# Splitting the layer stage's row gather between the GpSimd queue and SP, with a reworked index prefetch

A Trainium2 kernel in raw Bass, reviewed for correctness before it was run.

## The reference

~~~python
import numpy as np
import jax
import jax.numpy as jnp
def _softmax(x, axis=-1):
    return jax.nn.softmax(x, axis=axis)
def _gelu(x):
    return jax.nn.gelu(x, approximate=True)
def _silu(x):
    return jax.nn.silu(x)
def _sigmoid(x):
    return jax.nn.sigmoid(x)
def _layernorm(x, axis=-1, eps=1e-05):
    m = jnp.mean(x, axis=axis, keepdims=True)
    v = jnp.var(x, axis=axis, keepdims=True)
    return (x - m) / jnp.sqrt(v + eps)
def _scatter_add(tgt, idx, src, axis=0):
    return tgt.at[idx].add(src)
def _segment_sum(src, seg, n):
    return jax.ops.segment_sum(src, seg, n)
kernel_name = 'mk_gnn_resnorm_d2_gnn_r8_6d0a05'
def setup_inputs(seed: int=0):
    np.random.seed(seed)
    _w = jnp.asarray
    def _rec_inputs():
        import jax
        import jax.numpy as jnp
        _gk = jax.random.key(seed)
        x = -0.000202 + 1 * jax.random.normal(jax.random.fold_in(_gk, 1), (50000, 16), jnp.float32)
        _s = jax.random.randint(jax.random.fold_in(_gk, 2), (400000,), 0, 50000, jnp.int32)
        _d = jax.random.randint(jax.random.fold_in(_gk, 3), (400000,), 0, 50000, jnp.int32)
        _loop = jnp.arange(50000, dtype=jnp.int32)
        src = jnp.concatenate([_s, _d, _loop])
        dst = jnp.concatenate([_d, _s, _loop])
        _o = jnp.argsort(dst, stable=True)
        src = src[_o]
        dst = dst[_o]
        edge_type_6 = jax.random.randint(jax.random.fold_in(_gk, 13), (850000,), 0, 6, jnp.int32)
        edge_type_8 = jax.random.randint(jax.random.fold_in(_gk, 14), (850000,), 0, 8, jnp.int32)
        return (x, src, dst, edge_type_6, edge_type_8)
    x, src, dst, edge_type_6, edge_type_8 = _rec_inputs()
    def _L0_gnn_setup():
        import jax, jax.numpy as jnp
        import numpy as np
        N = 6250
        E_RAND = 200000
        IN = 8
        OUT = 8
        B = 16
        T = 5
        key = jax.random.key(seed)
        k1, k2, k3, k4, k5, k6 = jax.random.split(key, 6)
        x = jax.random.normal(k1, (N * IN, B), jnp.float32)
        loops = jnp.arange(N, dtype=jnp.int32)
        src = jnp.concatenate([loops, jax.random.randint(k2, (E_RAND,), 0, N, jnp.int32)])
        dst = jnp.concatenate([loops, jax.random.randint(k3, (E_RAND,), 0, N, jnp.int32)])
        edge_types = jnp.concatenate([jnp.ones(N, jnp.int32), jax.random.randint(k4, (E_RAND,), 2, T + 1, jnp.int32)])
        bound = 1.0 / np.sqrt(IN)
        W = jax.random.uniform(k5, (T, OUT, IN), jnp.float32, -bound, bound)
        Bv = jax.random.uniform(k6, (T, OUT), jnp.float32, -bound, bound)
        return dict(x=x, W=W, Bv=Bv, src=src, dst=dst, edge_types=edge_types)
    _L0_gnn_all = _L0_gnn_setup()
    _L0_gnn_in = {k: v for k, v in _L0_gnn_all.items() if k in ('W', 'Bv')}
    del _L0_gnn_all
    def _L1_gnn_setup():
        import jax, jax.numpy as jnp
        import numpy as np
        NUM_ENTITIES = 12500
        NUM_RELATIONS = 8
        NUM_CLASSES = 16
        HIDDEN = 16
        NUM_EDGES = 400000
        def rgcn_conv(x, src, dst, edge_type, W, root, bias):
            num_nodes = x.shape[0]
            x_src = x[src]
            msg = jnp.zeros((src.shape[0], W.shape[2]), x.dtype)
            for r in range(NUM_RELATIONS):
                msg = msg + jnp.where((edge_type == r)[:, None], x_src @ W[r], jnp.zeros((), x.dtype))
            cnt = jnp.zeros((num_nodes, NUM_RELATIONS), x.dtype).at[dst, edge_type].add(1.0)
            norm = 1.0 / jnp.maximum(cnt[dst, edge_type], 1.0)
            agg = jax.ops.segment_sum(msg * norm[:, None], dst, num_segments=num_nodes)
            return agg + x @ root + bias
        key = jax.random.key(seed)
        ks = jax.random.split(key, 9)
        s = 1.0 / np.sqrt(HIDDEN)
        edge_index = jax.random.randint(ks[0], (2, NUM_EDGES), 0, NUM_ENTITIES, dtype=jnp.int32)
        edge_type = jax.random.randint(ks[1], (NUM_EDGES,), 0, NUM_RELATIONS, dtype=jnp.int32)
        return {'embed': jax.random.normal(ks[2], (NUM_ENTITIES, HIDDEN), jnp.float32), 'W1': jax.random.normal(ks[3], (NUM_RELATIONS, HIDDEN, HIDDEN), jnp.float32) * s, 'root1': jax.random.normal(ks[4], (HIDDEN, HIDDEN), jnp.float32) * s, 'b1': jnp.zeros((HIDDEN,), jnp.float32), 'W2': jax.random.normal(ks[5], (NUM_RELATIONS, HIDDEN, NUM_CLASSES), jnp.float32) * s, 'root2': jax.random.normal(ks[6], (HIDDEN, NUM_CLASSES), jnp.float32) * s, 'b2': jnp.zeros((NUM_CLASSES,), jnp.float32), 'edge_index': edge_index, 'edge_type': edge_type}
    _L1_gnn_all = _L1_gnn_setup()
    _L1_gnn_in = {k: v for k, v in _L1_gnn_all.items() if k in ('W1', 'root1', 'b1', 'W2', 'root2', 'b2')}
    del _L1_gnn_all
    return {'x': x, 'src': src, 'dst': dst, 'edge_type_6': edge_type_6, 'edge_type_8': edge_type_8, 'L0_gnn_W': _L0_gnn_in['W'], 'L0_gnn_Bv': _L0_gnn_in['Bv'], 'L1_gnn_W1': _L1_gnn_in['W1'], 'L1_gnn_root1': _L1_gnn_in['root1'], 'L1_gnn_b1': _L1_gnn_in['b1'], 'L1_gnn_W2': _L1_gnn_in['W2'], 'L1_gnn_root2': _L1_gnn_in['root2'], 'L1_gnn_b2': _L1_gnn_in['b2']}
def reference(x, src, dst, edge_type_6, edge_type_8, L0_gnn_W, L0_gnn_Bv, L1_gnn_W1, L1_gnn_root1, L1_gnn_b1, L1_gnn_W2, L1_gnn_root2, L1_gnn_b2):
    import jax
    import jax.numpy as jnp
    def _L0_gnn_ref(x, W, Bv, src, dst, edge_types):
        import jax, jax.numpy as jnp
        import numpy as np
        N = 6250
        E_RAND = 200000
        IN = 8
        OUT = 8
        B = 16
        T = 5
        T_, OUT_, IN_ = W.shape
        Nn = x.shape[0] // IN_
        xr = x.reshape(Nn, IN_, -1)
        Wg = W[edge_types - 1]
        msg = jnp.einsum('eoi,eib->eob', Wg, xr[src])
        y = jax.ops.segment_sum(msg, dst, num_segments=Nn)
        yb = jax.ops.segment_sum(Bv[edge_types - 1], dst, num_segments=Nn)
        y = y + yb[:, :, None]
        return y.reshape(Nn * OUT_, -1)
    def _L1_gnn_ref(embed, W1, root1, b1, W2, root2, b2, edge_index, edge_type):
        import jax, jax.numpy as jnp
        import numpy as np
        NUM_ENTITIES = 12500
        NUM_RELATIONS = 8
        NUM_CLASSES = 16
        HIDDEN = 16
        NUM_EDGES = 400000
        def rgcn_conv(x, src, dst, edge_type, W, root, bias):
            num_nodes = x.shape[0]
            x_src = x[src]
            msg = jnp.zeros((src.shape[0], W.shape[2]), x.dtype)
            for r in range(NUM_RELATIONS):
                msg = msg + jnp.where((edge_type == r)[:, None], x_src @ W[r], jnp.zeros((), x.dtype))
            cnt = jnp.zeros((num_nodes, NUM_RELATIONS), x.dtype).at[dst, edge_type].add(1.0)
            norm = 1.0 / jnp.maximum(cnt[dst, edge_type], 1.0)
            agg = jax.ops.segment_sum(msg * norm[:, None], dst, num_segments=num_nodes)
            return agg + x @ root + bias
        src, dst = (edge_index[0], edge_index[1])
        h = rgcn_conv(embed, src, dst, edge_type, W1, root1, b1)
        h = jax.nn.relu(h)
        h = rgcn_conv(h, src, dst, edge_type, W2, root2, b2)
        return jax.nn.log_softmax(h, axis=1)
    edge_index = jnp.stack([src, dst])
    x = _layernorm(x + _L0_gnn_ref(x, L0_gnn_W, L0_gnn_Bv, src, dst, edge_type_6), axis=-1)
    x = _layernorm(x + _L1_gnn_ref(x, L1_gnn_W1, L1_gnn_root1, L1_gnn_b1, L1_gnn_W2, L1_gnn_root2, L1_gnn_b2, edge_index, edge_type_8), axis=-1)
    return x
_drawn_inputs = setup_inputs
def setup_inputs(seed=0):
    import zlib
    import numpy as np
    out = dict(_drawn_inputs(seed))
    spreads = {'L1_gnn_b1': (0.0, 0.1), 'L1_gnn_b2': (0.0, 0.418)}
    factors = {'L0_gnn_Bv': 8.0}
    for name, (base, spread) in spreads.items():
        noise = np.random.default_rng([zlib.crc32(name.encode()), seed]).standard_normal(out[name].shape)
        drawn = base * np.exp(spread * noise) if base else spread * noise
        out[name] = jnp.asarray(drawn.astype(out[name].dtype))
    for name, factor in factors.items():
        out[name] = (out[name] * factor).astype(out[name].dtype)
    return out
~~~

## The kernel before

This version passed the check below.

Parts that the change does not touch are left out, as marked.

~~~python
import concourse.bass as bass
from concourse import mybir
from contextlib import ExitStack
F32 = mybir.dt.float32
BF16 = mybir.dt.bfloat16
U16 = mybir.dt.uint16
I16 = mybir.dt.int16
I32 = mybir.dt.int32
ALU = mybir.AluOpType
ACT = mybir.ActivationFunctionType
AX = mybir.AxisListType
P = 128
FEAT = 16
NODES1 = 50000
EDGES = 850000
CH = 8
NODES0 = NODES1 // CH
ROW0 = CH * FEAT
TYPES0 = 5
RELS = 8
EPS = 1e-5
TILES = 6656
LISTS = P
PER = TILES // LISTS
COLS = PER * P
LAST_VALID = EDGES - (LISTS - 1) * COLS
FULL_TILES = EDGES // P
WINS = -(-NODES1 // P)
STEPS = 7040
SPAN_BITS = 6
SPAN = 1 << SPAN_BITS
SPANS = STEPS // SPAN
GROUP = 8
GROUPS = STEPS // GROUP
RING = 13
RTILES = RING * SPAN
TURNS = TILES // RTILES
HOLD = -(-(WINS - 1 + SPAN - 1) // SPAN)
ACC_WINS = 400
WINS0 = -(-NODES0 // P)
TAIL0 = NODES0 - (WINS0 - 1) * P
SPAN0 = 32
RING0 = 4
RTILES0 = RING0 * SPAN0
BLOCKS0 = TILES // SPAN0
PER_ROUND = 8
TILE_ROUNDS = BLOCKS0 // PER_ROUND
ROUNDS = -(-(FULL_TILES + WINS0) // (SPAN0 * PER_ROUND))
GATES = 220
PARTS = 4
TPW = 7
SETS = WINS0 // TPW
CHUNK = TPW * CH
assert TILES == TURNS * RTILES and TILES * P >= EDGES and STEPS >= FULL_TILES + WINS
assert STEPS - (WINS - 1) <= TILES and ACC_WINS >= WINS - 1 + GROUP and WINS0 == SETS * TPW
assert ROUNDS * PER_ROUND <= GATES and HOLD + 1 < RING and RING0 >= 3
class Steps:
    def __init__(self, eng, sem, done=0):
        self.eng, self.sem, self.n, self.done = eng, sem, 0, done
    def __call__(self, ins):
        ins.then_inc(self.sem, 1)
        self.n += 1
    def wait(self):
        self.eng.wait_ge(self.sem, self.done + self.n)
class Scope:
    def __init__(self, nc, ctx, prefix):
        self.nc, self.ctx, self.prefix = nc, ctx, prefix
        self.sems = []
        ctx.callback(self.clear)
# ... lines 70 to 73 left out
    def sb(self, name, shape, dt=F32):
        return self.ctx.enter_context(self.nc.sbuf_tensor(f"{self.prefix}_{name}", shape, dt))
    def ps(self, name, shape):
        return self.ctx.enter_context(self.nc.psum_tensor(f"{self.prefix}_{name}", shape, F32))
    def sem(self, name):
        self.sems.append(self.nc.alloc_semaphore(name=f"{self.prefix}_{name}"))
        return self.sems[-1]
    def block(self):
        return self.ctx.enter_context(self.nc.Block())
def fetch(pool, out, table, idx, count, landed):
    for j in range(count):
        pool.indirect_dma_start(out=out[:, j, :], out_offset=None, in_=table,
                                in_offset=bass.IndirectOffsetOnAxis(ap=idx[:, j:j + 1], axis=0)).then_inc(landed, 16)
def load_x(eng, env, x_sb, landed):
    eng.dma_start(x_sb[:, 0:WINS0 - 1, :], env.x[0:(WINS0 - 1) * P * CH, :]
                  .rearrange("(t n o) b -> n t (o b)", n=P, o=CH)).then_inc(landed, 16)
    eng.dma_start(x_sb[0:TAIL0, WINS0 - 1, :], env.x[(WINS0 - 1) * P * CH:NODES1, :]
                  .rearrange("(n o) b -> n (o b)", o=CH)).then_inc(landed, 16)
LIST_PARTS = ((0, 112), (112, 127))
def load_list(eng, to, frm, landed):
    for a, z in LIST_PARTS:
        eng.dma_start(to[a:z, :], frm[a * COLS:z * COLS].rearrange("(p c) -> p c", c=COLS)).then_inc(landed, 16)
    eng.dma_start(to[LISTS - 1:LISTS, 0:LAST_VALID],
                  frm[(LISTS - 1) * COLS:EDGES].rearrange("(p c) -> p c", p=1)).then_inc(landed, 16)
def stage_edges(nc, env):
    width = TYPES0 * ROW0
    with ExitStack() as ctx:
        s = Scope(nc, ctx, "ed")
        src = s.sb("src", [P, COLS], I32)
        typ6 = s.sb("typ6", [P, COLS], I32)
        typ8 = s.sb("typ8", [P, COLS], I32)
        flat = s.sb("flat", [P, COLS])
        x_sb = s.sb("x_sb", [P, WINS0, ROW0])
# ... lines 107 to 135 left out
        got = s.sb("got", [P, SPAN // PARTS, P], I32)
        pad = s.sb("pad", [16, (TILES * P - EDGES) // 16], I32)
        turn_ps = [s.ps(f"turn_ps{b}", [P, 512]) for b in range(2)]
        mul_ps = s.ps("mul_ps", [P, 2, 512])
        bend_ps = s.ps("bend_ps", [P, 512])
        wide_ps = [s.ps(f"wide_ps{b}", [P, 4, P]) for b in range(2)]
        small_in, x_in, last_in, src_in, type6_in, type8_in, dst_stored, padded, iotas = map(s.sem, (
            "small_in", "x_in", "last_in", "src_in", "type6_in", "type8_in", "dst_stored", "padded", "iotas"))
        mix_ready, staged, turned, back, multiplied, read_out, step = map(s.sem, (
            "mix_ready", "staged", "turned", "back", "multiplied", "read_out", "step"))
        below_ready, bend_ready, steps_ready, tables_ready, tables_out, tables_back = map(s.sem, (
            "below_ready", "bend_ready", "steps_ready", "tables_ready", "tables_out", "tables_back"))
        got_in, got_ready, got_turned, got_used = [s.sem(f"got_in{b}") for b in range(PARTS)], s.sem("got_ready"), s.sem(
            "got_turned"), s.sem("got_used")
        idx0_ready, idx1_ready, wide_turned, wide_read, idx_out = map(s.sem, (
            "idx0_ready", "idx1_ready", "wide_turned", "wide_read", "idx_out"))
        stored = [s.sem(f"stored{b}") for b in range(2)]
        block = s.block()
        table0 = env.table0.rearrange("(n r) f -> n (r f)", n=NODES0)
        batches = PER // 4
        half, part = SPAN // 2, SPAN // PARTS
        @block.sync
        def _(sp):
# ... lines 159 to 162 left out
                             ).then_inc(last_in, 16)
            left = FULL_TILES - (LISTS - 1) * PER
            sp.dma_start(last_i[LISTS - 1:LISTS, 0:left], strided[(LISTS - 1) * PER:, :].rearrange(
                "(p k) q -> p (k q)", k=left)).then_inc(last_in, 16)
            sp.wait_ge(padded, 2)
            load_x(sp, env, x_sb, x_in)
            sp.dma_start(env.dst_d[0:EDGES].rearrange("(a b) -> a b", a=2000),
                         env.dst.rearrange("(a b) -> a b", a=2000)).then_inc(dst_stored, 16)
            sp.dma_start(env.dst_d[EDGES:].rearrange("(a b) -> a b", a=16), pad[:, :]).then_inc(dst_stored, 16)
            sp.dma_start(env.gate_t[0:1, 0:BLOCKS0], env.dst[0:(BLOCKS0 - 1) * SPAN0 * P + 1]
                         [0::SPAN0 * P].rearrange("(a k) -> a k", a=1)).then_inc(dst_stored, 16)
            sp.wait_ge(padded, 5)
            load_list(sp, src, env.src, src_in)
            load_list(sp, typ6, env.type6, type6_in)
            load_list(sp, typ8, env.type8, type8_in)
            for t in range(WINS0):
                rows = TAIL0 if t == WINS0 - 1 else P
                sp.wait_ge(read_out, t + 1)
                sp.dma_start(table0[t * P:t * P + rows, :], out[0:rows, t % 2, :]).then_inc(stored[t % 2], 16)
            sp.wait_ge(tables_ready, 1)
            for to, frm in ((env.step_d, step_v), (env.step0_d, step_v0)):
                sp.dma_start(to.rearrange("(p j) -> p j", j=SPAN), frm[0:SPANS, :]).then_inc(tables_out, 16)
            for to, frm in ((env.first_d, first_w), (env.first0_d, first_w0)):
                sp.dma_start(to.rearrange("(p j) -> p j", j=SPAN // GROUP), frm[0:SPANS, :]).then_inc(tables_out, 16)
            sp.dma_start(env.gate_d.rearrange("(p j) -> p j", j=2), gate_w[0:SPANS, :]).then_inc(tables_out, 16)
            sp.dma_start(env.need_d.rearrange("(p j) -> p j", j=1), need[0:SPANS, :]).then_inc(tables_out, 16)
            sp.wait_ge(tables_out, 96)
            for to, frm in ((env.steps, env.step_d), (env.steps0, env.step0_d), (env.firsts, env.first_d),
                            (env.firsts0, env.first0_d), (env.gate_w, env.gate_d), (env.needs, env.need_d)):
                sp.dma_start(to[:, :], frm.rearrange("(a k) -> a k", a=1)).then_inc(tables_back, 16)
            sp.wait_ge(wide_read, batches)
            sp.dma_start(env.idx0_d, typ6[:, :]).then_inc(idx_out, 16)
            sp.wait_ge(wide_read, 2 * batches)
            sp.dma_start(env.idx1_d, typ8[:, :]).then_inc(idx_out, 16)
            sp.wait_ge(idx_out, 32)
            sp.wait_ge(tables_back, 96)
            sp.wait_ge(dst_stored, 48)
            for b in range(2):
                sp.wait_ge(stored[b], 16 * ((WINS0 + 1 - b) // 2))
        @block.gpsimd
        def _(pool):
            nc.gpsimd.iota(win_id[:, :], pattern=[[1, WINS]], base=0, channel_multiplier=0,
                           allow_small_or_imprecise_dtypes=True).then_inc(iotas, 1)
            nc.gpsimd.iota(step_id[:, :], pattern=[[1, SPAN]], base=0, channel_multiplier=SPAN,
                           allow_small_or_imprecise_dtypes=True).then_inc(iotas, 1)
            nc.gpsimd.iota(env.lane_id[:, :], pattern=[[1, P]], base=0, channel_multiplier=0,
                           allow_small_or_imprecise_dtypes=True).then_inc(iotas, 1)
            nc.gpsimd.iota(env.rel_id[:, :], pattern=[[1, RELS]], base=0, channel_multiplier=0,
                           allow_small_or_imprecise_dtypes=True).then_inc(iotas, 1)
            pool.wait_ge(steps_ready, 1)
            pool.wait_ge(dst_stored, 48)
            rows = env.dst_d.rearrange("(t q) -> t q", q=P)
            for b in range(PARTS):
                if b:
                    pool.wait_ge(got_turned, b * part // 4)
                fetch(pool, got[0:SPANS], rows, step_i[0:SPANS, b * part:(b + 1) * part], part, got_in[b])
        @block.scalar
        def _(act):
            for i in range(CH):
                act.dma_start(rep[i * FEAT:(i + 1) * FEAT, :],
                              env.w0[i:i + 1, :].to_broadcast([FEAT, TYPES0 * CH])).then_inc(small_in, 16)
            act.dma_start(bias_in[:, :], env.b0.rearrange("(a t) o -> a (t o)", a=1)).then_inc(small_in, 16)
            act.dma_start(env.ident[:, :], env.eye).then_inc(small_in, 16)
            act.wait_ge(x_in, 32)
            def stage(t):
                if t > 1:
                    act.wait_ge(turned, t - 1)
# ... lines 230 to 255 left out
            act.wait_ge(idx1_ready, 1)
            turned_lists(typ8, batches)
        @block.tensor
        def _(pe):
# ... lines 260 to 263 left out
            pe.wait_ge(mix_ready, 1)
            def turn(t):
                pe.wait_ge(staged, t + 1)
                if t > 1:
                    pe.wait_ge(back, t - 1)
                nc.tensor.transpose(turn_ps[t % 2][:, 0:P], xt[:, t % 2, :], env.ident[:, :]).then_inc(turned, 1)
            turn(0)
            for t in range(WINS0):
                if t + 1 < WINS0:
                    turn(t + 1)
                pe.wait_ge(back, t + 1)
                if t:
                    pe.wait_ge(read_out, t)
                for k, (a, z) in enumerate(((0, 512), (512, width))):
                    nc.tensor.matmul(mul_ps[:, k, 0:z - a], x_turned[:, t % 2, :], mix[:, a:z], start=True, stop=False)
                    last = nc.tensor.matmul(mul_ps[:, k, 0:z - a], one_row[:, :], bias_row[:, a:z],
# ... lines 280 to 304 left out
        def _(dve):
            st = Steps(dve, step)
            nc.vector.memset(last_i[:, :], NODES1).then_inc(padded, 1)
            nc.vector.memset(x_sb[:, WINS0 - 1, :], 0.0)
            nc.vector.memset(pad[:, :], NODES1)
            nc.vector.memset(env.gate_t[:, :], NODES1).then_inc(padded, 1)
            nc.vector.memset(src[:, LAST_VALID:], 0).then_inc(padded, 1)
            nc.vector.memset(typ6[:, LAST_VALID:], 0).then_inc(padded, 1)
            nc.vector.memset(typ8[:, LAST_VALID:], 0).then_inc(padded, 1)
            nc.vector.memset(one_row[:, :], 1.0)
            st(nc.vector.memset(ones[:, :], 1.0))
# ... lines 316 to 346 left out
            for b in range(2):
                view = cmp[:, 0:half * lasts].rearrange("p (j w) -> p j w", w=lasts)
                st(nc.vector.tensor_tensor(view, bend[:, 0:lasts].unsqueeze(1).to_broadcast([P, half, lasts]),
                                           step_id[:, b * half:(b + 1) * half].unsqueeze(2)
# ... lines 351 to 409 left out
def stage_sum0(nc, env):
    with ExitStack() as ctx:
# ... lines 412 to 435 left out
        def _(sp):
            def body(b, turn, k):
                sp.wait_ge(free, k + 1)
                sp.dma_start(idx[:, b, :], env.idx0_d[:, bass.ds(k * SPAN0, SPAN0)]).then_inc(idx_in[b], 16)
            each_block(sp, env.gate_t, NODES0, TILE_ROUNDS, body)
        @block.gpsimd
        def _(pool):
            pool.wait_ge(start, 1)
            def body(b, turn, k):
                pool.wait_ge(idx_in[b], (turn + 1) * 16)
                pool.sem_inc(claimed, 1)
                fetch(pool, rows[:, b * SPAN0:(b + 1) * SPAN0], env.table0, idx[:, b], SPAN0, landed[b])
            each_block(pool, env.gate_t, NODES0, TILE_ROUNDS, body)
        @block.tensor
        def _(pe):
            pe.wait_ge(start, 1)
            pe.sem_inc(free, 2)
            def body(b, turn, k):
                with pe.If(pe.value_load(env.gate_t[0:1, bass.ds(k, 1)]) < NODES0):
                    pe.wait_ge(landed[b], (turn + 1) * (16 * SPAN0))
                for g in range(per):
                    _, where = nc.values_load_multi_w_load_instructions(
# ... lines 458 to 472 left out
        def _(dve):
            nc.vector.memset(zero[:, :], 0.0)
            nc.vector.memset(env.acc0[:, :, :], 0.0)
            nc.vector.tensor_copy(iota_ps[:, 0:P], env.lane_id[:, :])
            nc.vector.memset(rows[:, :, :], 0.0).then_inc(start, 1)
            dve.wait_ge(start, 1)
            dve.sem_inc(added, 2)
            def body(b, turn, k):
                def add(g):
                    first = dve.value_load(env.firsts0[0:1, bass.ds(k * per + g, 1)], min_val=0, max_val=WINS0)
# ... lines 483 to 516 left out
class Table:
    def __init__(self, nc, env, s, values, weights, table, root_d, root_sb, by_window):
        self.nc, self.env, self.values = nc, env, values
        self.root_d, self.root_sb, self.by_window = root_d, root_sb, by_window
# ... lines 521 to 536 left out
    def load_weights(self, eng):
        for i in range(CH):
            eng.dma_start(self.rep[i * FEAT:(i + 1) * FEAT, 0:RELS * FEAT].rearrange("b (r c) -> b r c", c=FEAT),
                          self.w.rearrange("r b c -> b r c")).then_inc(self.weights_in, 16)
            eng.dma_start(self.rep[i * FEAT:(i + 1) * FEAT, RELS * FEAT:], self.root).then_inc(self.weights_in, 16)
    def make_mix(self, dve):
        nc, st = self.nc, Steps(dve, self.mix_step)
# ... lines 544 to 555 left out
    def pe(self, pe):
        nc = self.nc
        pe.wait_ge(self.mix_ready, 1)
        def turn(t):
            pe.wait_ge(self.staged, t + 1)
            if t > 1:
# ... lines 562 to 611 left out
    def sp(self, sp):
# ... lines 613 to 624 left out
        for b in range(2):
            sp.wait_ge(self.stored[b], self.per_tile() * ((WINS0 + 1 - b) // 2))
def stage_x1(nc, env, weights, table):
    slots = WINS0 * CH
    with ExitStack() as ctx:
# ... lines 630 to 671 left out
class Norm:
    def __init__(self, nc, env, s, ps):
# ... lines 674 to 683 left out
        small = ps[:, 3584:4096]
        self.ends_ps = small[0:RELS, 0:2 * P].rearrange("r (j p) -> r j p", j=2)
        self.start_ps = small[:, 2 * P:2 * P + 2 * RELS].rearrange("p (j r) -> p j r", j=2)
        self.wide_ps = small[:, 0:2 * P].rearrange("p (j q) -> p j q", j=2)
        self.turn_ps = [ps[:, b * 512:(b + 1) * 512].rearrange("q (k p) -> q k p", k=4) for b in (5, 6)]
# ... lines 689 to 694 left out
        self.back_row = s.sb("back_row", [P, P])
        self.ends = s.sb("ends", [P, 2, RELS])
        self.carry_in = s.sb("carry_in", [RELS, 2, P])
        self.carry_row = s.sb("carry_row", [RELS, 2, P])
        self.start_row = s.sb("start_row", [RELS, 2, P])
        self.start = s.sb("start", [P, 2, RELS])
        (self.padded, self.type_in, self.dst_in, self.summed, self.wide_ready, self.wide_turned, self.turned,
         self.rows_ready, self.returned, self.step, self.norm_ready, self.list_turned, self.list_read) = map(s.sem, (
             "padded", "type_in", "dst_in", "summed", "wide_ready", "wide_turned", "turned", "rows_ready", "returned",
             "nstep", "norm_ready", "list_turned", "list_read"))
# ... lines 705 to 715 left out
    def pe(self, pe):
# ... lines 717 to 724 left out
        for j in range(2):
            nc.tensor.transpose(self.start_ps[:, j, :], self.start_row[:, j, :],
                                ident[0:RELS, 0:RELS]).then_inc(self.returned, 1)
        pe.wait_ge(self.norm_ready, 1)
        for n in range(self.batches):
# ... lines 730 to 740 left out
    def dve(self, dve):
        nc, env = self.nc, self.env
        st = Steps(dve, self.step)
        nc.vector.memset(self.before[:, :], -1)
        nc.vector.memset(self.after[:, :], NODES1 + 1)
        nc.vector.memset(self.norm[:, :].bitcast(I32)[:, LAST_VALID:], 0).then_inc(self.padded, 1)
        dst = self.count[:, :].bitcast(I32)
# ... lines 748 to 763 left out
        for seg, col in ((self.in_first, first), (self.in_last, last)):
            st(nc.vector.tensor_scalar(seg, dst, col, -float(2 * RELS), ALU.is_equal, ALU.mult))
        st.wait()
        dve.sem_inc(self.wide_ready, 1)
# ... lines 768 to 772 left out
        st.wait()
        for r in range(RELS):
            for j, seg in enumerate((self.in_first, self.in_last)):
                st(nc.vector.tensor_scalar(self.junk, seg, float(r - 2 * RELS), 0.0, ALU.is_equal, ALU.add,
                                           accum_out=self.ends[:, j, r:r + 1]))
                st.wait()
# ... lines 779 to 786 left out
        dve.wait_ge(self.turned, 2)
        cont = self.cont_row[0:RELS, 1:P]
        st(nc.vector.tensor_tensor(self.carry_in[:, 0, 1:P], cont, self.ends_ps[:, 1, 0:P - 1], ALU.mult))
        st(nc.vector.tensor_tensor(self.carry_in[:, 1, 0:P - 1], cont, self.ends_ps[:, 0, 1:P], ALU.mult))
        st.wait()
        st(nc.vector.tensor_tensor_scan(self.carry_row[:, 0, :], self.pass_row[0:RELS, :], self.carry_in[:, 0, :], 0.0,
                                        ALU.mult, ALU.add))
        st(nc.vector.tensor_tensor_scan(self.carry_row[:, 1, ::-1], self.back_row[0:RELS, ::-1],
                                        self.carry_in[:, 1, ::-1], 0.0, ALU.mult, ALU.add))
        st.wait()
# ... lines 797 to 799 left out
        st.wait()
        dve.sem_inc(self.rows_ready, 1)
        dve.wait_ge(self.returned, 2)
        st(nc.vector.tensor_copy(self.start[:, :, :], self.start_ps[:, :, :]))
        st.wait()
        count = self.count
        for r in range(RELS):
            st(nc.vector.tensor_scalar(self.mine, self.rel, float(r), None, ALU.is_equal))
            st.wait()
            st(nc.vector.tensor_tensor_scan(count[:, :], self.keep[:, 0:COLS], self.mine, self.start[:, 0, r:r + 1],
                                            ALU.mult, ALU.add))
            st.wait()
            st(nc.vector.tensor_tensor_scan(count[:, ::-1], self.keep[:, COLS:0:-1], count[:, ::-1],
                                            self.start[:, 1, r:r + 1], ALU.mult, ALU.max))
            st.wait()
            st(nc.vector.copy_predicated(self.norm[:, :], self.mine.bitcast(U16), count[:, :]))
            st.wait()
        st(nc.vector.tensor_scalar_max(self.norm[:, :], self.norm[:, :], 1.0))
        st.wait()
        st(nc.vector.reciprocal(self.norm[:, :], self.norm[:, :]))
        st.wait()
        dve.sem_inc(self.norm_ready, 1)
    def carry_col(self, st, dst, j):
        col = self.start[:, j, 0:1]
        at = 0 if j == 0 else COLS - 1
        st(self.nc.vector.tensor_copy(col, dst[:, at:at + 1]))
        return col
def stage_layer(nc, env, name, table, bias, first_layer):
    with ExitStack() as ctx:
        s = Scope(nc, ctx, name)
        rows = s.sb("rows", [P, RTILES, FEAT])
        idx = s.sb("idx", [P, RING, SPAN], I32)
        hot = s.sb("hot", [P, 2, GROUP, P])
        zero = s.sb("zero", [1, P])
        bias_in = s.sb("bias_in", [P, FEAT])
        ps = s.ps("ps", [P, 8 * 512])
        free, claimed, started, hot_ready, multiplied, added, scaled, root_in, other_in, bias_added = map(
            s.sem, ("free", "claimed", "started", "hot_ready", "multiplied", "added", "scaled",
                    "root_in", "other_in", "bias_added"))
        idx_in = [s.sem(f"idx_in{b}") for b in range(RING)]
        landed = [s.sem(f"landed{b}") for b in range(RING)]
        norm = Norm(nc, env, s, ps) if first_layer else None
        sums = [ps[:, b * 512:b * 512 + GROUP * FEAT] for b in range(2)]
        lane_ps = ps[:, 2 * 512:2 * 512 + P]
        acc, root = env.acc, env.root
        per = SPAN // GROUP
        by_node = lambda d: d.rearrange("(w n) f -> n w f", n=P)
        block = s.block()
        @block.sync
        def _(sp):
            for b in range(RING):
                sp.dma_start(idx[:, b, :], env.idx1_d[:, b * SPAN:(b + 1) * SPAN]).then_inc(idx_in[b], 16)
            if norm:
                norm.sp(sp)
            sp.dma_start(bias_in[:, :], bias.rearrange("(a c) -> a c", a=1).to_broadcast([P, FEAT])
                         ).then_inc(root_in, 16)
            sp.wait_ge(started, 1)
            if first_layer:
                sp.dma_start(root, by_node(env.root1_d)).then_inc(root_in, 16)
            else:
                sp.dma_start(env.x1, by_node(env.x1_d)).then_inc(other_in, 16)
            with sp.Fori(0, TURNS - 1) as i:
                for b in range(RING):
                    sp.wait_ge(landed[b], (i + 1) * (16 * SPAN))
                    sp.dma_start(idx[:, b, :], env.idx1_d[:, bass.ds((i + 1) * RTILES + b * SPAN, SPAN)]
                                 ).then_inc(idx_in[b], 16)
            if not first_layer:
                sp.wait_ge(other_in, 16)
        @block.gpsimd
        def _(pool):
            pool.sem_inc(free, RING)
            with pool.Fori(0, TURNS) as i:
                for b in range(RING):
                    pool.wait_ge(idx_in[b], (i + 1) * 16)
                    pool.wait_ge(free, i * RING + b + 1)
                    pool.sem_inc(claimed, 1)
                    fetch(pool, rows[:, b * SPAN:(b + 1) * SPAN], table, idx[:, b], SPAN, landed[b])
        @block.scalar
        def _(act):
            if norm:
                norm.act(act)
                act.wait_ge(norm.list_read, norm.batches)
            with act.Fori(0, TURNS) as i:
                for b in range(RING):
                    act.wait_ge(landed[b], (i + 1) * (16 * SPAN))
                    for j in range(SPAN):
                        at = rows[:, b * SPAN + j, :]
                        last = nc.scalar.activation(at, at, ACT.Copy,
                                                    scale=env.big0[:, bass.ds((i * RING + b) * SPAN + j, 1)])
                    last.then_inc(scaled, 1)
        @block.tensor
        def _(pe):
            if norm:
                norm.pe(pe)
            pe.wait_ge(started, 1)
            def span(m):
                for g in range(per):
                    _, where = nc.values_load_multi_w_load_instructions(
                        env.steps[0:1, bass.ds(m * SPAN + g * GROUP, GROUP)], engines=[pe.engine],
                        min_val=0, max_val=RTILES * GROUP - 1)
                    pe.wait_ge(hot_ready, m * per + g + 1)
                    pe.wait_ge(added, m * per + g + 1)
                    nc.tensor.matmul(sums[g % 2], zero[:, :], zero[:, :], start=True, stop=False,
                                     skip_group_check=True)
                    for j, v in enumerate(where):
                        last = nc.tensor.matmul(sums[g % 2][:, bass.ds((v % GROUP) * FEAT, FEAT)], hot[:, g % 2, j, :],
                                                rows[:, bass.ds(v // GROUP, 1), :].rearrange("e a f -> e (a f)"),
                                                start=False, stop=True, skip_group_check=True)
                    last.then_inc(multiplied, 1)
            def wait_tiles(m):
                need = pe.value_load(env.needs[0:1, bass.ds(m, 1)], min_val=1, max_val=TURNS * RING)
                pe.wait_ge(scaled, need)
            with pe.Fori(0, HOLD) as m:
                wait_tiles(m)
                span(m)
            with pe.Fori(HOLD, SPANS) as m:
                wait_tiles(m)
                span(m)
                pe.sem_inc(free, 1)
        @block.vector
        def _(dve):
# ... lines 921 to 928 left out
            def span(m):
                def add(g):
                    first = dve.value_load(env.firsts[0:1, bass.ds(m * per + g, 1)], min_val=0, max_val=WINS - 1)
                    at = acc[:, bass.ds(first, GROUP), :]
                    dve.wait_ge(multiplied, m * per + g + 1)
                    dve.wait_ge(added, m * per + g + 2)
                    nc.vector.tensor_tensor(at, at, sums[g % 2].rearrange("n (w f) -> n w f", f=FEAT), ALU.add
                                            ).then_inc(added, 1)
                for g in range(per):
                    if g > 1:
                        add(g - 2)
                    local = env.local[:, bass.ds(m * SPAN + g * GROUP, GROUP)]
                    nc.vector.tensor_tensor(hot[:, g % 2, :, :], lane_ps.unsqueeze(1).to_broadcast([P, GROUP, P]),
                                            local.unsqueeze(2).to_broadcast([P, GROUP, P]), ALU.is_equal
                                            ).then_inc(hot_ready, 1)
                add(per - 2)
                add(per - 1)
            with dve.Fori(0, SPANS) as m:
                span(m)
            dve.wait_ge(root_in, 32 if first_layer else 16)
            nc.vector.tensor_tensor(root, root, bias_in[:, :].unsqueeze(1).to_broadcast([P, CH * WINS0, FEAT]),
                                    ALU.add).then_inc(bias_added, 1)
# ... lines 951 to 955 left out
            if first_layer:
                nc.vector.tensor_scalar(nodes, nodes, 0.0, None, ALU.max).then_inc(bias_added, 1)
                dve.wait_ge(bias_added, 3)
def stage_middle(nc, env, weights, table):
    with ExitStack() as ctx:
        s = Scope(nc, ctx, "mid")
        values = env.acc[:, 0:CH * WINS0, :].rearrange("n (t o) f -> n t (o f)", o=CH)
        root = env.root.rearrange("n (t o) f -> n t (o f)", o=CH)
        tb = Table(nc, env, s, values, weights, table, None, root, True)
        block = s.block()
        @block.sync
# ... lines 967 to 980 left out
def stage_output(nc, env):
    with ExitStack() as ctx:
        s = Scope(nc, ctx, "end")
        big = s.sb("big", [P, CHUNK, FEAT])
        stat1 = s.sb("stat1", [P, CHUNK])
        stat2 = s.sb("stat2", [P, CHUNK])
        step, asked, answered, finished, stored = map(s.sem, ("step", "asked", "answered", "finished", "stored"))
        block = s.block()
        @block.sync
        def _(sp):
            for c in range(TPW):
                sp.wait_ge(finished, c + 1)
                a, z = c * CHUNK, min((c + 1) * CHUNK, WINS - 1)
                sp.dma_start(env.out[a * P:z * P, :].rearrange("(w n) f -> n w f", n=P), env.acc[:, a:z, :]
                             ).then_inc(stored, 16)
            rest = NODES1 - (WINS - 1) * P
            sp.dma_start(env.out[(WINS - 1) * P:NODES1, :], env.acc[0:rest, WINS - 1, :]).then_inc(stored, 16)
            sp.wait_ge(stored, 16 * (TPW + 1))
        @block.scalar
# ... lines 1000 to 1008 left out
        @block.vector
        def _(dve):
            st = Steps(dve, step)
            stat = lambda v: v.unsqueeze(2).to_broadcast([P, CHUNK, FEAT])
            for c in range(TPW):
                here = env.acc[:, c * CHUNK:(c + 1) * CHUNK, :]
                x1 = env.x1[:, c * CHUNK:(c + 1) * CHUNK, :]
                def ask(n):
                    dve.sem_inc(asked, 1)
                    dve.wait_ge(answered, c * 3 + n)
                st(nc.vector.tensor_reduce(stat1[:, :], here, AX.X, ALU.max))
                st.wait()
                st(nc.vector.tensor_tensor(here, here, stat(stat1[:, :]), ALU.subtract))
                st.wait()
                ask(1)
                st(nc.vector.tensor_reduce(stat1[:, :], big[:, :, :], AX.X, ALU.add))
                st.wait()
                ask(2)
                st(nc.vector.tensor_tensor(here, here, stat(stat1[:, :]), ALU.subtract))
                st.wait()
                st(nc.vector.tensor_tensor(here, here, x1, ALU.add))
                st.wait()
                layer_norm(nc, st, here, big[:, :, :], stat1[:, :], stat2[:, :], CHUNK, lambda: ask(3))
                dve.sem_inc(finished, 1)
class Env:
    pass
def gnn_layers(nc, x, src, dst, type6, type8, w0, b0, w1, root1, bias1, w2, root2, bias2, eye, out):
    env = Env()
    env.x, env.src, env.dst, env.type6, env.type8, env.eye, env.out = x, src, dst, type6, type8, eye, out
    env.w0, env.b0 = w0, b0
    dram = lambda name, shape, dt=F32: nc.dram_tensor(name, shape, dt, kind="Internal").ap()
    env.dst_d = dram("dst_d", (TILES * P,), I32)
    env.idx0_d = dram("idx0_d", (P, TILES), I32)
    env.idx1_d = dram("idx1_d", (P, TILES), I32)
    env.step_d = dram("step_d", (STEPS,), I16)
    env.step0_d = dram("step0_d", (STEPS,), I16)
    env.first_d = dram("first_d", (GROUPS,), I32)
    env.first0_d = dram("first0_d", (GROUPS,), I32)
    env.gate_d = dram("gate_d", (GATES,), I32)
    env.need_d = dram("need_d", (SPANS,), I32)
    env.table0 = dram("table0", (NODES0 * TYPES0, ROW0))
    nodes = WINS0 * CH * P
    table1 = dram("table1", (NODES1 * RELS, FEAT))
    table2 = dram("table2", (nodes * RELS, FEAT))
    env.root1_d = dram("root1_d", (nodes, FEAT))
    env.x1_d = dram("x1_d", (nodes, FEAT))
    with ExitStack() as ctx:
        ctx.enter_context(nc.allow_non_contiguous_dma(reason="single columns of the edge list; nodes by window"))
        s = Scope(nc, ctx, "all")
        env.ident = s.sb("ident", [P, P])
        env.lane_id = s.sb("lane_id", [P, P])
        env.rel_id = s.sb("rel_id", [P, RELS])
        env.local = s.sb("local", [P, STEPS], BF16)
        env.steps = s.sb("steps", [1, STEPS], I16)
        env.firsts = s.sb("firsts", [1, GROUPS], I32)
        env.needs = s.sb("needs", [1, SPANS], I32)
        with ExitStack() as early:
            e = Scope(nc, early, "early")
            env.steps0 = e.sb("steps0", [1, STEPS], I16)
            env.firsts0 = e.sb("firsts0", [1, GROUPS], I32)
            env.gate_w = e.sb("gate_w", [1, GATES], I32)
            env.gate_t = e.sb("gate_t", [1, GATES], I32)
            stage_edges(nc, env)
            env.acc0 = e.sb("acc0", [P, WINS0 + GROUP, ROW0])
            stage_sum0(nc, env)
            stage_x1(nc, env, (w1, root1), table1)
        env.big0 = s.sb("big0", [P, COLS])
# ... lines 1076 to 1085 left out
def kernel(**inputs):
    import numpy as _np
    import concourse.bacc as _bacc
    from concourse import mybir as _mybir
    from concourse.bass_utils import run_bass_kernel_spmd as _run
    nc = _bacc.Bacc("TRN2", target_bir_lowering=False, num_devices=1)
    names = ["x", "src", "dst", "edge_type_6", "edge_type_8", "L0_gnn_W", "L0_gnn_Bv", "L1_gnn_W1",
             "L1_gnn_root1", "L1_gnn_b1", "L1_gnn_W2", "L1_gnn_root2", "L1_gnn_b2", "eye"]
    arrays, args = {}, []
    for name in names:
        a = _np.eye(P, dtype=_np.float32) if name == "eye" else _np.asarray(inputs[name])
        if name == "L0_gnn_W":
            a = a.transpose(2, 0, 1).reshape(CH, TYPES0 * CH)
        a = _np.ascontiguousarray(a)
        arrays[f"in_{name}_dram"] = a
        args.append(nc.dram_tensor(f"in_{name}_dram", a.shape, _mybir.dt.from_np(a.dtype), kind="ExternalInput").ap())
    args.append(nc.dram_tensor("out_0_dram", (NODES1, FEAT), _mybir.dt.float32, kind="ExternalOutput").ap())
# ... lines 1103 to 1106 left out
~~~

## The change

Each span of 64 tiles in `stage_layer` used to be gathered by 64 indirect DMAs on the GpSimd queue. The change leaves 63 of them there and gives the last tile to SP. SP reads the 128 row numbers of that tile into registers and issues one small direct DMA per row. SP also keeps the index ring filled about one turn ahead, double-buffers its own row numbers in `row_idx`, and drains its outstanding loads before the block ends. `idx1_d` is widened by one turn so that prefetches past the last span stay in bounds.

~~~diff
--- before.py
+++ after.py
@@ -32,8 +32,10 @@
 SPANS = STEPS // SPAN
 GROUP = 8
 GROUPS = STEPS // GROUP
 RING = 13
+BY_SP = 1
+BY_POOL = SPAN - BY_SP
 RTILES = RING * SPAN
 TURNS = TILES // RTILES
 HOLD = -(-(WINS - 1 + SPAN - 1) // SPAN)
 ACC_WINS = 400
@@ -192,9 +194,9 @@
                 sp.dma_start(to[:, :], frm.rearrange("(a k) -> a k", a=1)).then_inc(tables_back, 16)
             sp.wait_ge(wide_read, batches)
             sp.dma_start(env.idx0_d, typ6[:, :]).then_inc(idx_out, 16)
             sp.wait_ge(wide_read, 2 * batches)
-            sp.dma_start(env.idx1_d, typ8[:, :]).then_inc(idx_out, 16)
+            sp.dma_start(env.idx1_d[:, 0:TILES], typ8[:, :]).then_inc(idx_out, 16)
             sp.wait_ge(idx_out, 32)
             sp.wait_ge(tables_back, 96)
             sp.wait_ge(dst_stored, 48)
             for b in range(2):
@@ -829,41 +831,74 @@
         s = Scope(nc, ctx, name)
         rows = s.sb("rows", [P, RTILES, FEAT])
         idx = s.sb("idx", [P, RING, SPAN], I32)
         hot = s.sb("hot", [P, 2, GROUP, P])
+        row_idx = s.sb("row_idx", [1, 2, P], I32)
         zero = s.sb("zero", [1, P])
         bias_in = s.sb("bias_in", [P, FEAT])
         ps = s.ps("ps", [P, 8 * 512])
         free, claimed, started, hot_ready, multiplied, added, scaled, root_in, other_in, bias_added = map(
             s.sem, ("free", "claimed", "started", "hot_ready", "multiplied", "added", "scaled",
                     "root_in", "other_in", "bias_added"))
         idx_in = [s.sem(f"idx_in{b}") for b in range(RING)]
         landed = [s.sem(f"landed{b}") for b in range(RING)]
+        rows_in = [s.sem(f"rows_in{b}") for b in range(RING)]
+        row_idx_in = s.sem("row_idx_in")
         norm = Norm(nc, env, s, ps) if first_layer else None
         sums = [ps[:, b * 512:b * 512 + GROUP * FEAT] for b in range(2)]
         lane_ps = ps[:, 2 * 512:2 * 512 + P]
         acc, root = env.acc, env.root
         per = SPAN // GROUP
+        table_rows = NODES1 * RELS
         by_node = lambda d: d.rearrange("(w n) f -> n w f", n=P)
         block = s.block()
         @block.sync
         def _(sp):
-            for b in range(RING):
-                sp.dma_start(idx[:, b, :], env.idx1_d[:, b * SPAN:(b + 1) * SPAN]).then_inc(idx_in[b], 16)
+            def load_idx(n, b):
+                at = bass.ds(n * SPAN, SPAN) if not isinstance(n, int) else slice(n * SPAN, (n + 1) * SPAN)
+                sp.dma_start(idx[:, b, :], env.idx1_d[:, at]).then_inc(idx_in[b], 16)
+            def load_row_idx(n, half):
+                at = bass.ds(n * SPAN + BY_POOL, 1) if not isinstance(n, int) else slice(
+                    n * SPAN + BY_POOL, (n + 1) * SPAN)
+                sp.dma_start(row_idx[:, half, :], env.idx1_d[:, at].rearrange("q a -> a q")).then_inc(row_idx_in, 16)
+            def turn(i):
+                for b in range(RING):
+                    n = i * RING + b
+                    half = n % 2 if isinstance(i, int) else bass.ds(n % 2, 1)
+                    sp.wait_ge(row_idx_in, 16 * (n + 1))
+                    load_row_idx(n + 1, (n + 1) % 2 if isinstance(i, int) else bass.ds((n + 1) % 2, 1))
+                    sp.wait_ge(free, n + 1)
+                    for c in range(P // 4):
+                        _, where = nc.values_load_multi_w_load_instructions(
+                            row_idx[0:1, half, 4 * c:4 * c + 4], engines=[sp.engine],
+                            min_val=0, max_val=table_rows - 1)
+                        for j, v in enumerate(where):
+                            q = 4 * c + j
+                            sp.dma_start(rows[q:q + 1, b * SPAN + BY_POOL, :], table[bass.ds(v, 1), :]
+                                         ).then_inc(rows_in[b], 16)
+                    if isinstance(i, int) and n == 0:
+                        continue
+                    sp.wait_ge(landed[b - 1], (16 * BY_POOL) * ((i + 1) if b else i))
+                    load_idx(n + RING - 1, (b - 1) % RING)
+            for b in range(RING - 1):
+                load_idx(b, b)
+            load_row_idx(0, 0)
             if norm:
                 norm.sp(sp)
             sp.dma_start(bias_in[:, :], bias.rearrange("(a c) -> a c", a=1).to_broadcast([P, FEAT])
                          ).then_inc(root_in, 16)
+            load_idx(RING - 1, RING - 1)
+            turn(0)
             sp.wait_ge(started, 1)
             if first_layer:
                 sp.dma_start(root, by_node(env.root1_d)).then_inc(root_in, 16)
             else:
                 sp.dma_start(env.x1, by_node(env.x1_d)).then_inc(other_in, 16)
-            with sp.Fori(0, TURNS - 1) as i:
-                for b in range(RING):
-                    sp.wait_ge(landed[b], (i + 1) * (16 * SPAN))
-                    sp.dma_start(idx[:, b, :], env.idx1_d[:, bass.ds((i + 1) * RTILES + b * SPAN, SPAN)]
-                                 ).then_inc(idx_in[b], 16)
+            with sp.Fori(1, TURNS) as i:
+                turn(i)
+            for b in range(RING):
+                sp.wait_ge(idx_in[b], 16 * (TURNS + 1))
+            sp.wait_ge(row_idx_in, 16 * (TURNS * RING + 1))
             if not first_layer:
                 sp.wait_ge(other_in, 16)
         @block.gpsimd
         def _(pool):
@@ -872,17 +907,18 @@
                 for b in range(RING):
                     pool.wait_ge(idx_in[b], (i + 1) * 16)
                     pool.wait_ge(free, i * RING + b + 1)
                     pool.sem_inc(claimed, 1)
-                    fetch(pool, rows[:, b * SPAN:(b + 1) * SPAN], table, idx[:, b], SPAN, landed[b])
+                    fetch(pool, rows[:, b * SPAN:(b + 1) * SPAN], table, idx[:, b], BY_POOL, landed[b])
         @block.scalar
         def _(act):
             if norm:
                 norm.act(act)
                 act.wait_ge(norm.list_read, norm.batches)
             with act.Fori(0, TURNS) as i:
                 for b in range(RING):
-                    act.wait_ge(landed[b], (i + 1) * (16 * SPAN))
+                    act.wait_ge(landed[b], (i + 1) * (16 * BY_POOL))
+                    act.wait_ge(rows_in[b], (i + 1) * (16 * BY_SP * P))
                     for j in range(SPAN):
                         at = rows[:, b * SPAN + j, :]
                         last = nc.scalar.activation(at, at, ACT.Copy,
                                                     scale=env.big0[:, bass.ds((i * RING + b) * SPAN + j, 1)])
@@ -1038,9 +1074,9 @@
     env.w0, env.b0 = w0, b0
     dram = lambda name, shape, dt=F32: nc.dram_tensor(name, shape, dt, kind="Internal").ap()
     env.dst_d = dram("dst_d", (TILES * P,), I32)
     env.idx0_d = dram("idx0_d", (P, TILES), I32)
-    env.idx1_d = dram("idx1_d", (P, TILES), I32)
+    env.idx1_d = dram("idx1_d", (P, TILES + RTILES), I32)
     env.step_d = dram("step_d", (STEPS,), I16)
     env.step0_d = dram("step0_d", (STEPS,), I16)
     env.first_d = dram("first_d", (GROUPS,), I32)
     env.first0_d = dram("first0_d", (GROUPS,), I32)
~~~

## The check

The check is the build for the chip, then a run in the instruction-level simulator with its race detector on. The run must end, and the outputs must be finite and agree with the reference within bounds. The ways it can end:

A. it passes
B. a data race: two accesses to the same memory (SBUF, PSUM or DRAM) that nothing orders, a PSUM bank conflict among them
C. a semaphore race: a wait that different increments can meet, or an increment or clear that is not ordered with a wait and can change what the wait sees
D. deadlock or hang: instructions wait on each other for ever, whether the build finds the cycle, the simulator stops, or the run times out
E. NaN or inf turns up in an output or on the way
F. wrong values: finite, but they differ from the reference by more than the check allows
G. a read of memory that was never written or still holds another tile's data, or an access out of bounds
H. the build refuses the kernel: no space, an operand or instruction that the hardware rules do not allow, or a check of the builder such as low-precision accumulation
I. the chip stops the program with an error

## The review, before the run

Constants: TILES 6656, SPAN 64, RING 13, RTILES 832, TURNS 8, so there are 104 spans. HOLD is 8.

**Index ring, steady state.** `load_idx(n + RING - 1, (b - 1) % RING)` runs after `sp.wait_ge(landed[b - 1], ...)`. For b ≥ 1 it loads span 13(i+1)+(b−1) into slot b−1, after that slot's turn i has landed. For b = 0 it loads span 13i+12 into slot 12, after `landed[12]` reaches 1008·i. No slot is overwritten while GpSimd still reads it. Pool's `wait_ge(idx_in[b], (i + 1) * 16)` is met in all eight turns.

**Index ring, totals against the drain.** This place deserves the least trust. The drain is `for b in range(RING): sp.wait_ge(idx_in[b], 16 * (TURNS + 1))`, so every slot must reach 144.
- Slots 0 to 11 get one initial load from `for b in range(RING - 1): load_idx(b, b)`. Each also gets one load per turn for i = 0..7, from trips b = 1..12. That is 9 loads, or 144, and the wait is met.
- Slot 12 gets one load from `load_idx(RING - 1, RING - 1)`. Trip b = 0 of turn 0 takes `if isinstance(i, int) and n == 0: continue` and loads nothing. `sp.Fori(1, TURNS)` adds seven, for i = 1..7, with spans 25 to 103. That is 8 loads, or 128.

Nothing else increments `idx_in[12]`. Each DMA adds 16, so the semaphore stops at 128 against a wait for 144. SP never leaves the block of the first layer. Slot 12 has no past-the-end prefetch, because its last load is the real span 103; the uniform bound is one load too high for it.

**Progress before the drain.** `pool.sem_inc(free, RING)` covers all of turn 0. `landed[b-1]` depends on index loads SP has already issued and on a `free` count that SP's own `sp.wait_ge(free, n + 1)` has already passed. ACT needs `rows_in[b]` for span n, and SP issues those after `free ≥ n+1`. No cycle appears, so SP does reach the drain.

**`rows_in`.** There are 128 DMAs of 16 per slot and turn, which is 2048 and matches `16 * BY_SP * P`. The maximum is 16384. The next turn's increments follow `free`, which follows PE, `scaled` and ACT's wait, so reuse of the ring and of the semaphore is ordered.

**`landed`.** 63 fetches of 16 give 1008. ACT and SP both use BY_POOL.

**`row_idx`.** SP waits for 16(n+1) and only then issues load n+1, so one load is in flight per semaphore. The half being refilled was read by SP's own register loads for span n−1, earlier in program order. The total is 105 loads, or 1680, and the final wait on `row_idx_in` is exact.

**Rows region.** Pool writes columns 0 to 62 of a slot and SP writes column 63; the two are disjoint. Both wait on `free`.

**Bounds and unwritten data.** The furthest index read ends at (115+1)·64 = 7424, within 7488. Columns from 6656 on are never written, but they only reach int32 slots that nobody consumes. A strict DMA read check is a small risk. The highest `table_rows` index, 399999, fits both tables.

**Build.** In the dynamic loop, `row_idx[:, bass.ds(...), :]` is [1,1,128] against a [1,128] source. The register load likewise takes a [1,1,4] view. A strict shape check would refuse either one. SBUF grows by 1 KiB per partition. Fourteen more semaphores per layer look affordable.

**Numerics.** The same rows reach the same slots, and scaling and summation are unchanged.

A 3%, B 4%, C 3%, D 73%, E 1%, F 2%, G 5%, H 8%, I 1%.

Forecast: D.

## The result

The version read memory that it had not written, or went out of bounds.

~~~text
RuntimeError: Attempt to read data for DRAM tensor idx1_d accessed memory that's uninitialized
~~~

## The repair

A later version passed the same check. Against the failing version:

~~~diff
--- before.py
+++ after.py
@@ -189,20 +189,21 @@
             sp.dma_start(env.gate_d.rearrange("(p j) -> p j", j=2), gate_w[0:SPANS, :]).then_inc(tables_out, 16)
             sp.dma_start(env.need_d.rearrange("(p j) -> p j", j=1), need[0:SPANS, :]).then_inc(tables_out, 16)
             sp.wait_ge(tables_out, 96)
             for to, frm in ((env.steps, env.step_d), (env.steps0, env.step0_d), (env.firsts, env.first_d),
                             (env.firsts0, env.first0_d), (env.gate_w, env.gate_d), (env.needs, env.need_d)):
                 sp.dma_start(to[:, :], frm.rearrange("(a k) -> a k", a=1)).then_inc(tables_back, 16)
             sp.wait_ge(wide_read, batches)
             sp.dma_start(env.idx0_d, typ6[:, :]).then_inc(idx_out, 16)
             sp.wait_ge(wide_read, 2 * batches)
+            sp.dma_start(env.idx1_d[:, TILES:], typ8[:, 0:RTILES]).then_inc(idx_out, 16)
             sp.dma_start(env.idx1_d[:, 0:TILES], typ8[:, :]).then_inc(idx_out, 16)
-            sp.wait_ge(idx_out, 32)
+            sp.wait_ge(idx_out, 48)
             sp.wait_ge(tables_back, 96)
             sp.wait_ge(dst_stored, 48)
             for b in range(2):
                 sp.wait_ge(stored[b], 16 * ((WINS0 + 1 - b) // 2))
         @block.gpsimd
         def _(pool):
             nc.gpsimd.iota(win_id[:, :], pattern=[[1, WINS]], base=0, channel_multiplier=0,
                            allow_small_or_imprecise_dtypes=True).then_inc(iotas, 1)
             nc.gpsimd.iota(step_id[:, :], pattern=[[1, SPAN]], base=0, channel_multiplier=SPAN,
@@ -836,19 +837,19 @@
         zero = s.sb("zero", [1, P])
         bias_in = s.sb("bias_in", [P, FEAT])
         ps = s.ps("ps", [P, 8 * 512])
         free, claimed, started, hot_ready, multiplied, added, scaled, root_in, other_in, bias_added = map(
             s.sem, ("free", "claimed", "started", "hot_ready", "multiplied", "added", "scaled",
                     "root_in", "other_in", "bias_added"))
         idx_in = [s.sem(f"idx_in{b}") for b in range(RING)]
         landed = [s.sem(f"landed{b}") for b in range(RING)]
         rows_in = [s.sem(f"rows_in{b}") for b in range(RING)]
-        row_idx_in = s.sem("row_idx_in")
+        row_idx_in, rows_claimed = s.sem("row_idx_in"), s.sem("rows_claimed")
         norm = Norm(nc, env, s, ps) if first_layer else None
         sums = [ps[:, b * 512:b * 512 + GROUP * FEAT] for b in range(2)]
         lane_ps = ps[:, 2 * 512:2 * 512 + P]
         acc, root = env.acc, env.root
         per = SPAN // GROUP
         table_rows = NODES1 * RELS
         by_node = lambda d: d.rearrange("(w n) f -> n w f", n=P)
         block = s.block()
         @block.sync
@@ -861,18 +862,19 @@
                     n * SPAN + BY_POOL, (n + 1) * SPAN)
                 sp.dma_start(row_idx[:, half, :], env.idx1_d[:, at].rearrange("q a -> a q")).then_inc(row_idx_in, 16)
             def turn(i):
                 for b in range(RING):
                     n = i * RING + b
                     half = n % 2 if isinstance(i, int) else bass.ds(n % 2, 1)
                     sp.wait_ge(row_idx_in, 16 * (n + 1))
                     load_row_idx(n + 1, (n + 1) % 2 if isinstance(i, int) else bass.ds((n + 1) % 2, 1))
                     sp.wait_ge(free, n + 1)
+                    sp.sem_inc(rows_claimed, 1)
                     for c in range(P // 4):
                         _, where = nc.values_load_multi_w_load_instructions(
                             row_idx[0:1, half, 4 * c:4 * c + 4], engines=[sp.engine],
                             min_val=0, max_val=table_rows - 1)
                         for j, v in enumerate(where):
                             q = 4 * c + j
                             sp.dma_start(rows[q:q + 1, b * SPAN + BY_POOL, :], table[bass.ds(v, 1), :]
                                          ).then_inc(rows_in[b], 16)
                     if isinstance(i, int) and n == 0:
@@ -890,19 +892,19 @@
             turn(0)
             sp.wait_ge(started, 1)
             if first_layer:
                 sp.dma_start(root, by_node(env.root1_d)).then_inc(root_in, 16)
             else:
                 sp.dma_start(env.x1, by_node(env.x1_d)).then_inc(other_in, 16)
             with sp.Fori(1, TURNS) as i:
                 turn(i)
             for b in range(RING):
-                sp.wait_ge(idx_in[b], 16 * (TURNS + 1))
+                sp.wait_ge(idx_in[b], 16 * (TURNS + 1 if b < RING - 1 else TURNS))
             sp.wait_ge(row_idx_in, 16 * (TURNS * RING + 1))
             if not first_layer:
                 sp.wait_ge(other_in, 16)
         @block.gpsimd
         def _(pool):
             pool.sem_inc(free, RING)
             with pool.Fori(0, TURNS) as i:
                 for b in range(RING):
                     pool.wait_ge(idx_in[b], (i + 1) * 16)
~~~

## Which parts matter

Each of these was run through the same check:

- only the part of the repair at lines 198 to 199 (from `sp.dma_start(env.idx1_d[:, 0:TILES], typ8[:, :]).then_inc(idx_out, 16)`) of the failing version: deadlocked ("DeadlockException: Deadlock detected! / simulate(): machine quiescent with 5 timeline(s) still parked — deadlock: /   core 0 I-58316: parked on SemWait { wait: SyncWait { sync_type: semaphore, id: 122, ant_name: Some("l1_idx_in12"), wait_mode: sem_ge_imm, wait_value: Some(144), wait_reg: None }, receive_overhead_ns: 0 }")
- only the part of the repair at lines 845 to 845 (from `row_idx_in = s.sem("row_idx_in")`) of the failing version: read memory that it had not written, or went out of bounds, as before
- only the part of the repair at lines 899 to 899 (from `sp.wait_ge(idx_in[b], 16 * (TURNS + 1))`) of the failing version: read memory that it had not written, or went out of bounds, as before
- the repair without its part at lines 198 to 199 (from `sp.dma_start(env.idx1_d[:, 0:TILES], typ8[:, :]).then_inc(idx_out, 16)`) of the failing version: read memory that it had not written, or went out of bounds, as before
- the repair without its part at lines 870 to 870 (from `for c in range(P // 4):`) of the failing version: passed the check
- the repair without its part at lines 899 to 899 (from `sp.wait_ge(idx_in[b], 16 * (TURNS + 1))`) of the failing version: deadlocked ("DeadlockException: Deadlock detected! / simulate(): machine quiescent with 5 timeline(s) still parked — deadlock: /   core 0 I-58342: parked on SemWait { wait: SyncWait { sync_type: semaphore, id: 122, ant_name: Some("l1_idx_in12"), wait_mode: sem_ge_imm, wait_value: Some(144), wait_reg: None }, receive_overhead_ns: 0 }")

## Why

**Where the message comes from.** The change widens the index tensor, `env.idx1_d = dram("idx1_d", (P, TILES + RTILES), I32)`, to columns 0 to 7487. It narrows the store to the old part: `sp.dma_start(env.idx1_d[:, 0:TILES], typ8[:, :])`. Columns 6656 to 7487 exist but receive no data.

**The reads that reach them.** In `turn`, trip n issues `load_idx(n + RING - 1, (b - 1) % RING)`, which reads span n + 12. With TURNS = 8 and RING = 13, the last turn has n = 91 to 103.
- Trip n = 91 reads span 103, columns 6592 to 6655, the last written ones.
- Trip n = 92 (turn 7, b = 1) reads span 104, columns 6656 to 6719, all unwritten.
- Trips 93 to 103 continue to span 115, column 7423.
- Trip 103 also issues `load_row_idx(n + 1, ...)`, which reads column 104·64 + 63 = 6719.

That makes thirteen reads of unwritten DRAM per call of `stage_layer`. The first in code order is in trip 92, well before the drain loop that follows `sp.Fori(1, TURNS)`. The simulator refuses the read itself, whether or not anyone uses the bytes.

**The second fault behind it.** The drain asks every slot for `16 * (TURNS + 1)` = 144. Slots 0 to 11 receive nine loads. Slot 12 receives `load_idx(RING - 1, RING - 1)` and one load per trip b = 0 of turns 1 to 7, because turn 0 takes the `continue`. That is eight loads, or 128. All of them stand in SP's code before the wait, so nothing remains that could raise the semaphore.

**What the runs decide.**
- With only the part at lines 198 to 199, the uninitialised read is gone. The run then deadlocks on `l1_idx_in12` with wait value 144. So the unwritten columns caused the reported message, and the wait was a separate fault hidden behind it.
- With only the part at line 899, or the repair without lines 198 to 199, the read fails as before.
- The repair without line 899 deadlocks as above.
- The repair without line 870, `sp.sem_inc(rows_claimed, 1)`, passes. That increment has nothing to do with either fault. Line 845 alone changes nothing, and without line 870 its new semaphore is only allocated.

So lines 198 to 199 and line 899 are the two needed parts.

**Cure or silence.** `sp.dma_start(env.idx1_d[:, TILES:], typ8[:, 0:RTILES])` fills the extra turn, and the raised `sp.wait_ge(idx_out, 48)` covers the third store. The filler's values do not matter. SP issues a slot's ninth load after `landed` has shown that GpSimd's eighth and last turn of that slot is complete, so GpSimd never uses it. The register loads that follow the last `row_idx` refill, those of trip 103, read the other half. The repair therefore makes surplus prefetches legal and keeps them. Leaving those prefetches out, with the drain counts lowered to match, would remove the reads themselves (not run). The line 899 change is a true cure: it makes the bound equal to the increments.

**Not settled.** The message names neither column nor instruction, so trip 92 as the first offender follows from code order. The other four parked timelines in the deadlock are not named.

## On a chip

By the code, the uninitialised read should do no harm on a chip: it stays inside `idx1_d`, and no engine uses the loaded words, so only the checker objects. The drain behind it would do harm, since slot 12's semaphore ends at 128 against a wait for 144; the Trainium skill's page "Debugging Trainium Hangs" lists unsatisfiable semaphore waits among the causes of hangs. No chip run is shown.

## The review in hindsight

The review saw the fault and set it aside: "Columns from 6656 on are never written, but they only reach int32 slots that nobody consumes. A strict DMA read check is a small risk." It rated as unlikely that the check would object to an unwritten read whose value nobody uses. The check counts the read itself.

The review also never ordered its two findings. Its own bound, "(115+1)·64 = 7424", shows loads far past column 6655. Solving n + 12 ≥ 104 gives n = 92, inside the last turn and before the drain loop in SP's code. The argument behind "SP does reach the drain", that no cycle holds SP up, was right: with lines 198 to 199 repaired the run does park at that wait. Under this check, though, the read stops the run first, so G had to come before D.

The slot 12 arithmetic was right. The run with only lines 198 to 199 repaired deadlocks on exactly that semaphore at 144. It was a real second fault, but not the first to fire.

## What to carry to other kernels

When a prefetch runs past the end and a buffer is widened to keep it in bounds, check that the added part is also written. The simulator here refused a DMA read of unwritten DRAM even though nothing used the data. When two faults are found, place both in the code order of the engine that meets them, because the one that stops the run first hides the other. Count the increments per ring slot against a uniform drain bound: a skipped trip in a peeled first turn can leave one slot a load short.
